# A change to a kernel

A Trainium2 kernel in raw Bass. Each change is traced through the code before it is run; then its result is given, and at the end why.

## The inputs

From the reference program:

~~~python
kernel_name = 'mk_adaln_ffn_d2_seqx_r8_da0e74'
~~~

The reference program's inputs, by name, type and shape:

~~~text
x: float32 [128, 32, 128]
fside_BxS_0: float32 [128, 32]
cond_1024: float32 [128, 128]
L0_ffn_gate_weight: float32 [8, 128]
L0_ffn_gate_bias: float32 [8]
L0_ffn_up_weights: float32 [8, 64, 128]
L0_ffn_down_weights: float32 [8, 128, 64]
L0_ffn_shared_up_weight: float32 [256, 128]
L0_ffn_shared_down_weight: float32 [128, 256]
L1_cond_Wz: float32 [256, 128]
L1_cond_bz: float32 [128]
L1_cond_Wr: float32 [256, 128]
L1_cond_br: float32 [128]
L1_cond_Wh: float32 [256, 128]
L1_cond_bh: float32 [128]
L1_cond_Wp: float32 [128, 128]
L1_cond_bp: float32 [128]
L1_ffn_ln1_w: float32 [128]
L1_ffn_ln1_b: float32 [128]
L1_ffn_w_qkv: float32 [128, 384]
L1_ffn_w_proj: float32 [128, 128]
L1_ffn_ln2_w: float32 [128]
L1_ffn_ln2_b: float32 [128]
L1_ffn_gate_w: float32 [128, 8]
L1_ffn_gate_b: float32 [8]
L1_ffn_w1: float32 [8, 128, 512]
L1_ffn_w2: float32 [8, 512, 128]
~~~

## The kernel

This version passes the check below. Parts that the changes do not touch are left out, as marked.

~~~python
import concourse.bass as bass
from concourse import mybir
from contextlib import ExitStack
F32 = mybir.dt.float32
BF16 = mybir.dt.bfloat16
I32 = mybir.dt.int32
ALU = mybir.AluOpType
ACT = mybir.ActivationFunctionType
AX = mybir.AxisListType
P = 128
B, N, D = 128, 32, 128
T = B * N
G = T // P
BG = P // N
MU, TOL, EPS, ITERS = 0.1, 1e-9, 1e-12, 31
class Memory:
    def __init__(self, nc, ctx):
        self.nc, self.ctx = nc, ctx
    def sb(self, name, shape, dt=F32):
        return self.ctx.enter_context(self.nc.sbuf_tensor(name, shape, dt))
    def ps(self, name, shape, dt=F32):
        return self.ctx.enter_context(self.nc.psum_tensor(name, shape, dt))
    def sem(self, name):
        return self.ctx.enter_context(self.nc.semaphore(name))
class Chain:
    def __init__(self, eng, sem, start=0):
        self.eng, self.sem, self.n = eng, sem, start
    def step(self, ins):
        ins.then_inc(self.sem, 1)
        self.n = self.n + 1
        self.eng.wait_ge(self.sem, self.n)
class Constants:
    def __init__(self, mem):
        self.ident = mem.sb("ident", [P, P])
        self.ones = mem.sb("ones", [P, P])
GROUPS_S = 4
TG = G // GROUPS_S
TI = TG // BG
def sinkhorn(nc, io, consts, K, KT, u_last, v_last, early, late, x_n):
    ident, ones = consts.ident, consts.ones
    NG, W, BW = GROUPS_S, T // GROUPS_S, TG * BG
    WIDE = 36
# ... lines 43 to 49 stand in the diff
        neg_tol = mem.sb("neg_tol", [P, 1])
# ... lines 51 to 57 stand in the diff
        ksum = mem.sb("ksum", [P, NG])
        r_blk = mem.sb("r_blk", [P, G, BG])
        u_pad = mem.sb("u_pad", [P, NG, BG, TI * WIDE])
# ... lines 61 to 63 left out
        inv_u = mem.sb("inv_u", [P, NG, TG])
        held_u = mem.sb("held_u", [P, NG, TG])
        u_hist = mem.sb("u_hist", [P, (ITERS + 3) * G])
# ... lines 67 to 76 stand in the diff
        ps_t = [t[:, 2 * D:2 * D + BW].rearrange("p (c i q) -> p c i q", c=BG, q=BG) for t in ps_g]
        ps_s = mem.ps("ps_sum", [P, 512])
        ps_k = [mem.ps(f"ps_k{k}", [P, HT * P]) for k in range(KBANKS)]
        s = {n: mem.sem("s_" + n) for n in ("made", "clear", "r_in", "c_in", "k_exp", "k_mm", "kt_done", "sums_mm", "summed",
                                            "floors", "diffed", "u_read", "judged", "overs", "v_kept", "held", "seen", "kdone")}
        v_mm, v_den, t_mm, v_ready, u_mm, turned, inv_done, u_kept = (
            mem.sem("s_" + n) for n in ("v_mm", "v_den", "t_mm", "v_ready", "u_mm", "turned", "inv_done", "u_kept"))
        u_ready = [mem.sem(f"s_u_ready{h}") for h in range(NG)]
        x_in = [mem.sem(f"s_x_in{k}") for k in range(HALVES)]
# ... lines 86 to 89 left out
        with nc.Block(no_gpsimd_drain=True) as block:
            @block.sync
            def _(sp):
# ... lines 93 to 115 left out
                sp.dma_start(late.w_qkv[:].rearrange("p k d -> p (k d)"), io["w_qkv"]).then_inc(late.loaded, 16)
                sp.dma_start(late.w_proj[:, 0:D], io["w_proj"]).then_inc(late.loaded, 16)
            @block.gpsimd
            def _(pool):
# ... lines 120 to 122 left out
                c.step(g.affine_select(out=ident[:], in_=ident[:], compare_op=ALU.not_equal, fill=1.0,
                                       base=0, pattern=[[-1, P]], channel_multiplier=1))
                v = own_batch[:].rearrange("p (b n) -> p b n", n=1)
                c.step(g.memset(own_batch[:], 1.0))
                c.step(g.affine_select(out=v, in_=v, compare_op=ALU.is_ge, fill=0.0, base=0,
                                       pattern=[[-N, BG], [0, 1]], channel_multiplier=1))
                c.step(g.affine_select(out=v, in_=v, compare_op=ALU.is_ge, fill=0.0, base=N - 1,
                                       pattern=[[N, BG], [0, 1]], channel_multiplier=-1))
# ... lines 131 to 138 left out
                for base in (0, -ABOVE):
                    c.step(g.affine_select(out=pick[:], in_=pick[:], compare_op=ALU.not_equal, fill=1.0, base=base,
                                           pattern=[[-1, BG], [-32, BG], [-BG, TI]], channel_multiplier=1))
# ... lines 142 to 150 stand in the diff
                with nc.gpsimd.Fori(0, NG * ITERS, NG) as i:
                    pool.wait_ge(u_kept, i + NG)
                    pool.wait_ge(s["u_read"], i + NG)
# ... lines 154 to 164 left out
            def _(act):
# ... lines 166 to 173 left out
                def judge_and_keep(i):
# ... lines 175 to 177 left out
                    fn(over[:, 1, :], over[:, 0, :], ACT.Relu, bias=neg_tol[:],
                       accum_out=moved[:].rearrange("p t h -> p (t h)")[:, bass.ds(i, 1)]).then_inc(s["judged"], NG)
                    act.wait_ge(s["judged"], i + NG)
# ... lines 181 to 193 left out
                act.wait_ge(s["made"], READY)
                judge_and_keep(0)
                with nc.scalar.Fori(NG, NG * ITERS, NG) as i:
# ... lines 197 to 200 left out
            def _(pe):
                mm = nc.tensor.matmul
                pe.wait_ge(s["made"], IDENT)
                for _ in range(8):
                    mm(ps_g[3][:, 0:P], ident[:], ident[:], start=True, stop=True)
# ... lines 206 to 213 left out
                def sums(h):
                    if h >= 1:
                        pe.wait_ge(s["summed"], h)
                    for i in range(TI):
                        for j in range(BG):
                            t = h * TG + j * TI + i
                            last = mm(ps_s[32 * j:32 * j + 32, 0:D], ones_pad[:, 32 * i:32 * i + 32], K[:, t * D:(t + 1) * D],
                                      start=i == 0, stop=i == TI - 1)
                    last.then_inc(s["sums_mm"], 1)
                def to_columns(h):
                    for i in range(TI):
                        for j in range(BG):
                            t = h * TG + j * TI + i
                            last = mm(ps_v[h][32 * j:32 * j + 32, :], u_pad[:, h, j, 32 * i:32 * i + 32], K[:, t * D:(t + 1) * D],
                                      start=i == 0, stop=i == TI - 1)
                    last.then_inc(v_mm, 1)
                def turn(h):
                    for q in range(4):
                        last = mm(ps_g[h][32 * q:32 * q + 32, 2 * D:2 * D + BW], den_v[:, h, 32 * q:32 * q + 32],
                                  pick[:].rearrange("p c j i -> p (c j i)"), start=True, stop=True)
                    last.then_inc(t_mm, 1)
                def to_rows(h):
                    for i in range(TI):
                        for c in range(BG):
                            b = c * G + h * TG + i * BG
# ... lines 239 to 245 stand in the diff
                    pe.wait_ge(v_den, i + 1)
                    turn(0)
                    pe.wait_ge(u_ready[3], i + 1)
                    to_columns(3)
                    pe.wait_ge(v_den, i + 2)
                    turn(1)
                    pe.wait_ge(v_den, i + 3)
                    turn(2)
                    pe.wait_ge(v_ready, i + 1)
                    to_rows(0)
                    pe.wait_ge(v_den, i + 4)
                    turn(3)
# ... lines 258 to 263 stand in the diff
                    transposed(2 * h + 1)
                    sums(h)
                    if h == NG - 1:
                        pe.wait_ge(v_den, 2)
                        turn(1)
                    pe.wait_ge(u_ready[h], 1)
                    to_columns(h)
                    if h == NG - 2:
                        pe.wait_ge(s["made"], READY)
# ... lines 273 to 278 left out
                pe.wait_ge(v_ready, 2)
                to_rows(1)
                pe.wait_ge(v_den, 4)
                turn(3)
# ... lines 283 to 295 stand in the diff
                v = nc.vector
                tt = v.tensor_tensor
                v.memset(u_pad[:], 0.0).then_inc(s["clear"], 1)
                v.memset(v_pad[:], 0.0).then_inc(s["clear"], 1)
                dve.wait_ge(s["made"], OWN)
                dve.wait_ge(s["clear"], 2)
                dve.wait_ge(s["r_in"], 16)
                for h in range(NG):
                    here = slice(h * TG, (h + 1) * TG)
                    tt(diagonal_u(h), r_t[:, here, None].broadcast_to([P, TG, BG]),
                       own_batch[:, None, :].broadcast_to([P, TG, BG]), ALU.mult).then_inc(u_ready[h], NG)
# ... lines 307 to 310 left out
                dve.wait_ge(s["made"], SIDED)
                def scaled(k):
                    ts = slice(k * HT, (k + 1) * HT)
                    dve.wait_ge(s["k_mm"], k + 1)
                    tt(KT[:].rearrange("p (q t n) -> p q t n", q=BG, n=N)[:, :, ts, :],
                       ps_k[k % KBANKS][:].rearrange("p (t q n) -> p q t n", q=BG, n=N),
                       c_t[:].rearrange("p (q t) -> p q t", q=BG)[:, :, ts, None].broadcast_to([P, BG, HT, N]),
                       ALU.mult).then_inc(s["kt_done"], 1)
                def lowest(h):
                    dve.wait_ge(s["sums_mm"], h + 1)
                    v.tensor_reduce(ksum[:, h:h + 1], ps_s[:, 0:D], AX.X, ALU.add).then_inc(s["summed"], 1)
                    dve.wait_ge(s["summed"], h + 1)
                    v.tensor_scalar(floor[:, h:h + 1], ksum[:, h:h + 1], EPS, side[:, 0:1], ALU.max, ALU.mult).then_inc(s["floors"], 1)
                def invert(h, i):
                    dve.wait_ge(t_mm, i + h + 1)
                    dve.wait_ge(s["v_kept"], i + NG)
                    v.reciprocal(diagonal_v(h), ps_t[h]).then_inc(v_ready, 1)
                def turn_back(h, i):
                    dve.wait_ge(u_mm, i + h + 1)
                    v.transpose(den_u[:, h, 0:D], ps_u[h]).then_inc(turned, 1)
                def inverse(h, i):
                    dve.wait_ge(turned, i + h + 1)
                    dve.wait_ge(u_kept, i + h + 1)
                    v.reciprocal(inv_u[:, h, :].rearrange("p (i q) -> p q i", q=BG),
                                 den_u[:, h, :].rearrange("p (q w) -> p q w", w=33)[:, :, 0:TG]
                                 .rearrange("p q (i a) -> p q i a", a=BG)[:, :, :, 0]).then_inc(inv_done, 1)
                def spread(h, i):
                    dve.wait_ge(inv_done, i + h + 1)
                    v.scalar_tensor_tensor(out=diagonal_u(h), in0=inv_u[:, h, :, None].broadcast_to([P, TG, BG]), scalar=1.0 / EPS,
                                           in1=r_blk[:, h * TG:(h + 1) * TG, :], op0=ALU.min, op1=ALU.mult).then_inc(u_ready[h], NG)
                def one_round(i):
                    invert(0, i)
                    invert(1, i)
                    invert(2, i)
                    finish(i)
                def finish(i):
                    turn_back(0, i)
                    invert(3, i)
                    inverse(0, i)
                    turn_back(1, i)
                    spread(0, i)
                    inverse(1, i)
                    turn_back(2, i)
                    spread(1, i)
                    inverse(2, i)
                    spread(2, i)
                    turn_back(3, i)
                    inverse(3, i)
                    spread(3, i)
                for h in range(NG):
                    scaled(2 * h)
                    scaled(2 * h + 1)
                    lowest(h)
                    if h >= NG - 2:
                        invert(h - NG + 2, 0)
# ... lines 366 to 380 stand in the diff
                              v_hist[:, bass.ds(k * B, B)].rearrange("p (g c w) -> p g c w", c=BG, w=TG))
                dve.wait_ge(u_kept, NG * ITERS + NG)
                v.tensor_copy(u_last[:], u_hist[:, bass.ds(k * G + G, G)])
class EarlyWeights:
    def __init__(self, mem):
# ... lines 386 to 395 left out
        self.gru_in = mem.sem("gru_in")
        self.ffn_in = mem.sem("ffn_in")
        self.gate_in = mem.sem("gate_in")
        self.pref = mem.sem("pref")
class LateWeights:
    COUNT = 6
    def __init__(self, mem):
        self.w_qkv = mem.sb("w_qkv", [P, 3, D])
# ... lines 404 to 412 left out
        self.loaded = mem.sem("late_in")
class Schedule:
    J, JR, STEPS = 6, 4, 4
    ORDER = (4, 5, 0, 1, 2, 3)
    QS = N // STEPS
    PAIRS = QS * J
# ... lines 419 to 422 left out
    def __init__(self):
        J, STEPS = self.J, self.STEPS
        self.shared = [self.ORDER[p % J] >= self.JR for p in range(self.PAIRS)]
# ... lines 426 to 428 left out
        for t in range(N):
            here = []
            for s in range(3 if t % 2 else 2):
                behind = (t + 1) // STEPS + 1
                due = [p for p in downs if p // J <= behind]
# ... lines 434 to 439 left out
        self.act_at = [[] for _ in range(N)]
        self.gate_at = [[] for _ in range(N)]
        self.add_at = [[] for _ in range(N)]
        self.late = []
        for t in range(N):
            for s, (what, p) in enumerate(self.slots[t]):
# ... lines 446 to 453 left out
                if what == "down" and p % J == J - 1:
                    self.add_at[t].append(p // J)
# ... lines 456 to 461 left out
        self.last_gate = [max(self.gates[p] for p in range(q * J, q * J + J) if not self.shared[p]) for q in range(self.QS)]
# ... lines 463 to 468 left out
def plan_ffn_gru(nc, io, consts, K, KT, u_last, v_last, pt_n, x_n, x1, ys, early, late, norm, xn_t, setup, tables):
    ident = consts.ident
    E, GE = 8, 4
    CH = 4
    W = 512
    CB = CH * BG
# ... lines 475 to 477 left out
    Z, R, C = range(3)
    S = Schedule()
    J, JR, STEPS, QS, ORDER = S.J, S.JR, S.STEPS, S.QS, S.ORDER
# ... lines 481 to 484 left out
    with ExitStack() as ctx:
        mem = Memory(nc, ctx)
# ... lines 487 to 518 left out
        LG = st.STEPS
# ... lines 520 to 527 left out
        u_turned, u_out, timed, u_mm, pt_ready, l_mm, scored, dve_s, cleared, w_turned, w_out0, w_out, w_back0, w_back1 = (
            mem.sem("p_" + n) for n in ("u_turned", "u_out", "timed", "u_mm", "pt_ready", "l_mm", "scored", "dve", "cleared",
# ... lines 530 to 539 left out
        h_mm, y_mm, relu_done, squared, gated, y_read = (
            mem.sem("f_" + n) for n in ("h_mm", "y_mm", "relu_done", "squared", "gated", "y_read"))
        r_mm, r_out, folded_mm = (mem.sem("r_" + n) for n in ("mm", "out", "folded"))
        ps_turn = (ps_h[0], ps_h[1], ps_y[0], ps_y[1])
        gates_mm, c_mm, p_mm, r_done, z_done, c_done, h_done, rh_done, y_done, own = (
            mem.sem("g_" + n) for n in ("gates_mm", "c_mm", "p_mm", "r_done", "z_done", "c_done", "h_done", "rh_done",
                                        "y_done", "own"))
        with nc.Block(no_gpsimd_drain=True) as block:
            @block.sync
            def _(sp):
# ... lines 550 to 578 left out
            def _(pool):
# ... lines 580 to 586 left out
                c.step(g.affine_select(out=block_mask[:], in_=block_mask[:], compare_op=ALU.is_ge, fill=0.0, base=0,
                                       pattern=[[-DK, J4], [-J4 * DK, R4]], channel_multiplier=1))
                c.step(g.affine_select(out=block_mask[:], in_=block_mask[:], compare_op=ALU.is_ge, fill=0.0,
                                       base=DK - 1, pattern=[[DK, J4], [J4 * DK, R4]], channel_multiplier=-1))
                c.step(g.memset(row_mask[:], 1.0))
                c.step(g.affine_select(out=row_mask[:], in_=row_mask[:], compare_op=ALU.is_ge, fill=0.0, base=0,
                                       pattern=[[-N, R4]], channel_multiplier=1))
                c.step(g.affine_select(out=row_mask[:], in_=row_mask[:], compare_op=ALU.is_ge, fill=0.0, base=N - 1,
                                       pattern=[[N, R4]], channel_multiplier=-1))
# ... lines 596 to 603 left out
                c.step(g.affine_select(out=setup.before[:], in_=setup.before[:], compare_op=ALU.is_ge, fill=0.0, base=-1,
                                       pattern=[[1, P]], channel_multiplier=-1))
# ... lines 606 to 626 left out
                for part in range(N // LG):
# ... lines 628 to 634 left out
                    ts = slice(part * LG, (part + 1) * LG)
                    six, gap, total, var = st.six[:, ts, :], st.gap[:, ts], st.total[:, ts], st.var[:, ts]
                    rough, scale, shift = st.rough[:, ts], st.scale[:, ts], st.shift[:, ts]
                    if part == N // LG - 1:
                        pool.wait_ge(st.powered, 1)
                        c.step(g.tensor_scalar(var, st.mean_var[:, :, 1], 1.0, LN_EPS, ALU.mult, ALU.add))
                        g.tensor_tensor(scale, var, st.half[:, ts], ALU.pow).then_inc(st.powered, 1)
# ... lines 642 to 659 left out
            def _(pe):
                mm = nc.tensor.matmul
# ... lines 662 to 674 left out
                def hidden(p):
# ... lines 676 to 679 left out
                    mm(ps_h[p % 2][:], up[:, j * P:(j + 1) * P], pt_n[:, q * W:(q + 1) * W], start=True, stop=True).then_inc(h_mm, 1)
                def output(p):
# ... lines 682 to 688 left out
                    mm(ps_y[q % 2][:], down[:, ORDER[k], :], held(p), start=k == 0, stop=k == J - 1).then_inc(y_mm, 1)
# ... lines 690 to 759 left out
                def turn_back(pair):
                    if pair == N // 2 - 1:
                        pe.wait_ge(st.level_last, 2)
                    else:
                        pe.wait_ge(st.level, 2 * pair + 2)
                    for k in range(2):
                        last = nc.tensor.transpose(back_at[pair][:, k * B:(k + 1) * B], st.xh[:, (2 * pair + k) % st.SLOTS, :], ident[:])
                    last.then_inc(st.b_mm, 1)
# ... lines 768 to 771 left out
                for t in range(N):
# ... lines 773 to 783 left out
                    mm(ps_r[:, 0:B], wh[:, R, :], h, start=False, stop=True).then_inc(gates_mm, 1)
                    mm(ps_c[0][:, B:2 * B], wh[:, Z, :], h, start=False, stop=True).then_inc(gates_mm, 1)
# ... lines 786 to 791 left out
                    mm(ps_c[1][:, 0:B], wh[:, C, :], rh[:], start=False, stop=True).then_inc(c_mm, 1)
                    if t >= 1:
                        pe.wait_ge(st.out, S.outs_before[t])
                        pe.wait_ge(st.f_out, t - 1)
                        for pair in S.backs_at.get(t, ()):
                            turn_back(pair)
# ... lines 798 to 803 left out
                    if k == STEPS - 1 and q < QS - 1:
                        pe.wait_ge(y_done, t + 1)
                        mm(ps_p[:, 0:B], wp[:], st.y[:, t % st.SLOTS, :], start=True, stop=True).then_inc(p_mm, 1)
                    ffn(slots[2:])
                def stay_warm(count):
                    for _ in range(count):
                        mm(ps_h[0][:, 0:P], ident[:], ident[:], start=True, stop=True)
                pe.wait_ge(r_out, 5)
                pe.wait_ge(st.out, TAIL // 2 - 2)
                stay_warm(4)
                turn_step(N - 1)
                turn_back(TAIL // 2 - 2)
                turn_back(TAIL // 2 - 1)
# ... lines 817 to 823 stand in the diff
                def rectify(p):
                    n = S.relus[p]
                    act.wait_ge(h_mm, p + 1)
# ... lines 827 to 869 left out
                for t in range(N):
                    q, k = divmod(t, STEPS)
                    act.wait_ge(gates_mm, t * 2 + 1)
                    fn(gate[:, R, :], ps_r[:, 0:B], ACT.Sigmoid, bias=bias[:, R:R + 1]).then_inc(r_done, 1)
# ... lines 874 to 903 left out
            def _(dve):
                v = nc.vector
                tt = v.tensor_tensor
                def gating(p):
                    q, k = divmod(p, J)
# ... lines 909 to 918 left out
                def add(q):
                    dve.wait_ge(y_mm, S.ys[q * J + J - 1])
# ... lines 921 to 1008 left out
                for t in range(N):
# ... lines 1010 to 1018 left out
                    tt(quarters(rh), quarters(gate[:, R, :]), h, ALU.mult).then_inc(rh_done, 1)
# ... lines 1020 to 1068 left out
class FirstNorm:
    STEPS = 4
    SLOTS = 8
    def __init__(self, mem):
# ... lines 1073 to 1084 left out
        self.f_mm, self.f_out, self.stats, self.own, self.powered, self.level, self.b_mm, self.out, self.y_kept = (
            mem.sem("n_" + n) for n in ("f_mm", "f_out", "stats", "own", "powered", "level", "b_mm", "out", "y_kept"))
        self.shifted, self.level_last = (mem.sem("n_" + n) for n in ("shifted", "level_last"))
class Setup:
    MASKS, RANKS, FILL, TABLES = 6, 10, 12, 19 + 8
    def __init__(self, mem):
# ... lines 1091 to 1095 left out
        self.before = mem.sb("before", [P, P], BF16)
# ... lines 1097 to 1104 left out
        self.eps_in, self.made, self.ones_in, self.carried = (
            mem.sem("t_" + n) for n in ("eps_in", "made", "ones_in", "carried"))
# ... lines 1107 to 1111 left out
TABLE = 32
# ... lines 1113 to 1117 left out
class Tables:
    def __init__(self, mem, sorted_x):
# ... lines 1120 to 1127 left out
        self.early_sent = mem.sem("early_sent")
        self.sent = mem.sem("sent")
        self.made = mem.sem("tables_made")
        self.filled = mem.sem("filled")
# ... lines 1132 to 1137 left out
        self.last = [f + k - 1 for f, k in zip(self.first, self.SIZES)]
def attend_route_experts(nc, io, consts, ys, xn_t, turned_x1, spare, rows, late, setup, tables, sorted_x, w1, w2, w_ready):
    ident, ones = consts.ident, consts.ones
    E = E_MOE
    CB = 8
    NC = B // CB
    GR = CB // BG
    J, R, DK = 4, 4, 8
    DE = DK + 1
    CT = CB * N
    A = CB * J
    SCALE = 1.0 / float(DK) ** 0.5
    S = RouteGroups()
# ... lines 1151 to 1153 left out
    w_qkv, w_proj, gate_b = late.w_qkv, late.w_proj, late.gate_b
    block_mask, row_mask, eps, vb, prefer = setup.block_mask, setup.row_mask, setup.eps, setup.vb, setup.prefer
    before, every, carry, carry_first, lane = setup.before, setup.every, setup.carry, setup.carry_first, setup.lane
# ... lines 1157 to 1170 left out
    with ExitStack() as ctx:
        mem = Memory(nc, ctx)
        head_mask = mem.sb("head_mask", [P, J])
# ... lines 1174 to 1179 stand in the diff
        most = mem.sb("most", [P, R, GR * J])
        prob = mem.sb("prob", [P, 2, GR * J, R, N])
        prob_t = mem.sb("prob_t", [P, GR, J, P])
        proj_t = mem.sb("proj_t", [P, D])
        inv = mem.sb("inv", [P, A])
        on = mem.sb("on", [P, 2, CT])
        o_t = mem.sb("o_t", [P, 2, CT])
# ... lines 1187 to 1215 left out
        past = mem.sb("past", [P, TABLE, E - 1])
# ... lines 1217 to 1222 left out
        base = mem.sb("base1", [P, TABLE])
        ps_s = mem.ps("ps_ss", [P, R, 512])
        ps_qk = mem.ps("ps_qk", [P, 2, CT])
        ps_v = mem.ps("ps_vv", [P, 512])
        ps_t = mem.ps("ps_pt", [P, J * P])
        ps_o = mem.ps("ps_o", [P, J * P])
        scores_view = ps_s[:, :, 0:CT].rearrange("p r (a k) -> p r a k", k=N)
        ps_ot = ps_v[:, CT:512]
        ps_x = (ps_qk[:].rearrange("p k n -> p (k n)"), ps_v)
        ps_h = (ps_s[:, 1, :], ps_s[:, 2, :])
        ps_y = (ps_s[:, 3, :], ps_o, ps_t)
        loaded = [mem.sem(f"m_loaded{k}") for k in range(SEMS)]
        stored = [mem.sem(f"m_stored{k}") for k in range(YBUFS)]
        xh_out, x_mm, x_out, w_early, w_near, h_mm, h_out, y_mm, r_out, y_out = (
            mem.sem("m_" + n) for n in ("xh_out", "x_mm", "x_out", "w_early", "w_near", "h_mm", "h_out", "y_mm", "r_out", "y_out"))
# ... lines 1238 to 1246 left out
        gate_out = ps_v[:, CT:CT + 8]
        mixed = ps_o[:, 0:A * DE].rearrange("p (a e) -> p a e", e=DE)
        names = ("qk_mm", "v_mm", "s_mm", "t_mm", "o_mm", "ot_mm", "p_mm", "r_mm",
                 "qk_out", "exp_done", "t_out", "ot_out", "rooted",
                 "max_done", "sub_done", "v_out", "on_done", "x2_done", "summed", "row_ends", "hot_done", "slots_done",
                 "own", "heads", "v_read", "scoring", "rows_made", "g_mm", "g_out")
        (qk_mm, v_mm, s_mm, t_mm, o_mm, ot_mm, p_mm, r_mm, qk_out, exp_done, t_out, ot_out,
         rooted, max_done, sub_done, v_out, on_done, x2_done, summed, row_ends, hot_done, slots_done,
         own, heads, v_read, scoring, rows_made, g_mm, g_out) = (mem.sem("t_" + n) for n in names)
# ... lines 1256 to 1259 left out
        ranked = ps_s[:, 0, CT:CT + (PAIR + 1) * E].rearrange("p (t e) -> p t e", e=E)
        with nc.Block(no_gpsimd_drain=True) as block:
            @block.sync
            def _(sp):
# ... lines 1264 to 1294 left out
            def _(pool):
# ... lines 1296 to 1312 left out
                def place_values(k):
# ... lines 1314 to 1316 left out
                    g.tensor_tensor(vb[:, k % 2].rearrange("p b j r e -> p (b j) r e")[:, :, :, 0:DK],
                                    vn[:, k % 2, :].rearrange("p (a d) -> p a d", d=DK)[:, :, None, :].broadcast_to([P, A, R, DK]),
                                    row_mask[:, None, :, None].broadcast_to([P, A, R, DK]), ALU.mult).then_inc(v_out, 1)
# ... lines 1320 to 1322 left out
                c.step(g.iota(rows[:, :, TOKEN], pattern=[[N, G]], base=0, channel_multiplier=1,
# ... lines 1324 to 1362 left out
            def _(pe):
                mm = nc.tensor.matmul
                def past(c, n):
                    return not isinstance(c, int) or c >= n
                def batches_of(c):
                    return xn_t[:, c * CB:(c + 1) * CB, :] if isinstance(c, int) else xn_t[:, bass.ds(c * CB, CB), :]
                def project(c, bank=ps_qk):
                    if past(c, 2) and not past(c, 3):
                        pe.wait_ge(qk_out, 1)
                    elif past(c, 2):
                        pe.wait_ge(qk_out, c)
                    mm(bank[:, 0, :], w_qkv[:, 0, :], batches_of(c), start=True, stop=True)
                    mm(bank[:, 1, :], w_qkv[:, 1, :], batches_of(c), start=True, stop=True).then_inc(qk_mm, 1)
                def values(c):
                    if past(c, 1):
                        pe.wait_ge(v_read, c)
                    if past(c, 3):
# ... lines 1380 to 1385 stand in the diff
                    pe.sem_inc(scoring, 1)
                    for n in range(CB * R):
                        g, q, r = n // 16, (n + n // 4) % 4, n % 4
                        b = g * BG + q
                        band = slice(32 * r, 32 * r + 32)
                        last = mm(ps_s[32 * q:32 * q + 32, r, g * P:(g + 1) * P], qs[band, b, :],
                                  km[band, b].rearrange("p j n -> p (j n)"), start=True, stop=True)
                    last.then_inc(s_mm, 1)
                def turn(c, k):
                    pe.wait_ge(exp_done, c + 1)
                    if past(c, 1):
                        pe.wait_ge(t_out, c * 2)
                    if past(c, 2):
                        pe.wait_ge(x2_done, c - 1)
                    for g, bank in enumerate((ps_t, ps_o)):
                        if g == 1 and not past(c, 1):
                            pe.wait_ge(g_out, 4)
                        if g == 1 and past(c, 1):
                            pe.wait_ge(on_done, c)
                        for j in range(J):
                            last = nc.tensor.transpose(bank[:, j * P:(j + 1) * P],
                                                       prob[:, k, g * J + j].rearrange("p r n -> p (r n)"), ident[:])
                        last.then_inc(t_mm, 1)
                def mix(c, k):
                    pe.wait_ge(t_out, c * 2 + 2)
                    pe.wait_ge(v_out, c + 1)
                    for g in range(GR):
                        for j in range(J):
                            for q in range(BG):
                                at = (g * J + j) * R * DE
                                last = mm(ps_o[32 * q:32 * q + 32, at:at + R * DE], prob_t[:, g, j, q * N:(q + 1) * N],
                                          vb[:, k, g * BG + q, j].rearrange("p r e -> p (r e)"), start=True, stop=True)
                    last.then_inc(o_mm, 1)
                def turn_output(c, k):
                    pe.wait_ge(on_done, c + 1)
                    if past(c, 1):
# ... lines 1422 to 1427 left out
                def project_output(c, k, i):
                    pe.wait_ge(state_in[k], i * 16)
                    pe.wait_ge(ot_out, c + 1)
                    if past(c, 1):
# ... lines 1432 to 1434 left out
                    for g in range(GR):
                        mm(ps_p[:, g * WIDE:(g + 1) * WIDE], o_t[:, k, g * P:(g + 1) * P], w_proj[:], start=True, stop=False)
                        last = mm(ps_p[:, g * WIDE:(g + 1) * WIDE], state[:, k, g * P:(g + 1) * P], late.turn_gate[:], start=False, stop=True)
                    last.then_inc(p_mm, 1)
                def rank(i):
# ... lines 1440 to 1442 left out
                    mm(ranked, ident[:], carry[:, None, :].broadcast_to([P, PAIR + 1, E]), start=True, stop=False)
                    mm(ranked[:, 0:PAIR, :], before[:], hot[:], start=False, stop=False)
                    for t in range(PAIR):
                        last = mm(ranked[:, t + 1:PAIR + 1, :], every[:], hot[:, t, None, :].broadcast_to([P, PAIR - t, E]),
                                  start=False, stop=t == PAIR - 1)
                    last.then_inc(r_mm, 1)
                def head(c, k, i):
                    if k == 0 and past(c, 2):
                        pe.wait_ge(sub_done, c)
                        rank(i)
                    if k == 1 and past(c, 3):
                        pe.wait_ge(slots_done, i + 1)
                    scores(c)
                    if past(c, 2):
                        turn_output(c - 2, k)
                    if past(c, 1):
                        turn(c - 1, 1 - k)
                    if not isinstance(c, int) or c + 1 < NC:
                        if not past(c, 1):
                            project(2)
                        elif past(c, 2):
                            project(c + 1)
                        values(c + 1)
                def tail(c, k, i):
                    if past(c, 2):
                        project_output(c - 2, k, i)
                    if past(c, 1):
                        mix(c - 1, 1 - k)
                def body(c, k, i):
                    head(c, k, i)
                    tail(c, k, i)
                pe.wait_ge(late.loaded, 16 * late.COUNT)
                pe.wait_ge(made, RANKS)
                project(0)
                values(0)
                mm(gate_out, consts.ones[:], late.gate_scaled[:], start=True, stop=True)
                nc.tensor.transpose(ps_o[:, 8:8 + D], w_proj[:, 0:D], ident[:]).then_inc(g_mm, 1)
                project(1, ps_second)
                body(0, 0, 0)
                pe.wait_ge(g_out, 2)
                mm(ps_o[:, WIDE:WIDE + 8], proj_t[:], late.turn_gate[:, D:WIDE], start=True, stop=True)
                mm(ps_o[:, WIDE + 8:WIDE + 16], consts.ones[:], late.gate_shift[:], start=True, stop=True).then_inc(g_mm, 1)
                body(1, 1, 0)
                head(2, 0, 1)
                with nc.tensor.Fori(1, NC // 2 - 1, 1) as i:
# ... lines 1488 to 1505 left out
                def up(d):
# ... lines 1507 to 1513 left out
                    for q in range(Q):
                        last = mm(ps_h[d % 2][:, q * P:(q + 1) * P], w1_near[:, d % NEAR, q * P:(q + 1) * P], x_t[:, d % 2, :],
                                  start=True, stop=True)
                    last.then_inc(h_mm, 1)
                def down(d, words):
# ... lines 1519 to 1522 left out
                    for q in range(Q):
                        last = mm(ps_y[d % len(ps_y)][:, 0:D], hid_t[:, d % 2, q, :], w2[:, bass.ds(at + q * D, D)],
# ... lines 1525 to 1530 left out
                for _ in range(4):
                    mm(ps_h[0][:, 0:P], ident[:], ident[:], start=True, stop=True)
# ... lines 1533 to 1550 left out
                    if d == 2:
                        rank(NC // 2 + 2)
            @block.scalar
            def _(act):
# ... lines 1555 to 1567 stand in the diff
                def rows_out(c):
                    act.wait_ge(p_mm, c + 1)
                    nc.scalar.copy(rows[:, 2 * c:2 * c + 2, 0:WIDE], ps_p.rearrange("p (t d) -> p t d", d=WIDE)).then_inc(x2_done, 1)
# ... lines 1571 to 1579 left out
                        nc.scalar.copy(prob_t[:, g].rearrange("p j n -> p (j n)"), bank[:]).then_inc(t_out, 1)
                def output(c):
                    act.wait_ge(ot_mm, c + 1)
# ... lines 1583 to 1589 stand in the diff
                    if c >= 2:
                        output(c - 2)
                    if c == 1:
                        heads_apart(2)
                    if c >= 1:
                        turned(c - 1)
                    if c != 1 and c + 1 < NC:
                        heads_apart(c + 1)
# ... lines 1598 to 1652 left out
            def _(dve):
                v = nc.vector
                tt, ts, stt = v.tensor_tensor, v.tensor_scalar, v.scalar_tensor_tensor
                c = Chain(dve, own)
                dve.wait_ge(made, 3)
# ... lines 1658 to 1663 stand in the diff
                def below_most(k):
                    dve.wait_ge(s_mm, k + 1)
                    if k >= 1:
                        dve.wait_ge(sub_done, k)
                    v.tensor_reduce(most[:], scores_view, AX.X, ALU.max).then_inc(max_done, 1)
# ... lines 1669 to 1671 left out
                    tt(prob[:, k % 2].rearrange("p a r n -> p r a n"), scores_view,
                       most[:, :, :, None].broadcast_to([P, R, GR * J, N]), ALU.subtract).then_inc(sub_done, 1)
# ... lines 1674 to 1682 left out
                def turn_values(k):
# ... lines 1684 to 1686 left out
                    v.transpose(vn[:, k % 2, :], ps_v[:, 0:CT]).then_inc(v_read, 1)
# ... lines 1688 to 1692 left out
                def moments(n):
# ... lines 1694 to 1700 left out
                    c.step(ts(var[:, gs], var[:, gs], 1.0 / D, LN_EPS, ALU.mult, ALU.add))
# ... lines 1702 to 1705 left out
                def choose(n):
# ... lines 1707 to 1712 left out
                    c.step(v.tensor_reduce(top[:, gs], logits[:, gs, :], AX.X, ALU.max))
                    c.step(tt(eq[:, gs, :], logits[:, gs, :], top[:, gs, None].broadcast_to(wide), ALU.is_equal))
                    c.step(tt(eq[:, gs, :], eq[:, gs, :], prefer[:, None, :].broadcast_to(wide), ALU.mult))
                    c.step(v.tensor_reduce(top[:, gs], eq[:, gs, :], AX.X, ALU.max))
                    tt(hot[:], eq[:, gs, :], top[:, gs, None].broadcast_to(wide), ALU.is_equal).then_inc(hot_done, 1)
                def place(n):
# ... lines 1719 to 1722 left out
                    with nc.allow_low_precision(reason="one nonzero term of each sum"):
                        v.tensor_reduce(tables.slot_i[:, gs], eq[:, gs, :], AX.X, ALU.add).then_inc(slots_done, 1)
# ... lines 1725 to 1750 left out
                c.step(ts(tiles_i[:], tiles_i[:], P.bit_length() - 1, None, ALU.logical_shift_right))
                c.step(v.tensor_copy(early_full[:], tiles_i[:]))
                c.step(v.tensor_tensor_scan(out=early_end[:, 1:1 + E], data0=ones[:, 0:E], data1=early_full[:], initial=0.0,
                                            op0=ALU.mult, op1=ALU.add))
                c.step(tt(past[:, early, :], early_end[:, None, 1:E].broadcast_to(wide),
# ... lines 1756 to 1764 left out
                with nc.allow_low_precision(reason="whole numbers below two to the power of 24"):
                    v.tensor_reduce(tables.early_packed_i[:], digits[:, early].rearrange("p (w k) -> p w k", k=PACK),
                                    AX.X, ALU.add).then_inc(tables.made, 1)
# ... lines 1768 to 1841 left out
                with nc.allow_low_precision(reason="whole numbers below two to the power of 24"):
                    v.tensor_reduce(tables.packed_i[:], digits[:].rearrange("p (w k) -> p w k", k=PACK),
                                    AX.X, ALU.add).then_inc(tables.made, 1)
# ... lines 1845 to 1863 left out
def adaln_ffn(nc, io):
    with ExitStack() as ctx:
# ... lines 1866 to 1875 left out
        w_ready = keep.sem("w_ready")
# ... lines 1877 to 1928 left out
~~~

## The check

Each version is built for the chip and then run in the instruction-level simulator with its race detector on. The run must end, and the outputs must be finite and agree with the reference within bounds. A version can fail by a data race, a semaphore race, a deadlock, NaN or inf, wrong values, a read of memory that it has not written, or a refusal by the build. The simulator fills memory that was never written with NaN and refuses most reads of bytes that still belong to an earlier tile.

## Change 1, to the kernel above

~~~diff
--- before.py
+++ after.py
@@ -43,7 +43,7 @@
     HT, KBANKS = TG // 2, 3
     HALVES = G // HT
     ABOVE = TI * BG
-    IDENT, OWN, PADDED, SIDED, READY = 2, 5, 8, 13, 21
+    IDENT, OWN, PADDED, SIDED, READY = 2, 5, 8, 13, 22
     with ExitStack() as ctx:
         mem = Memory(nc, ctx)
         own_batch = mem.sb("own_batch", [P, BG])
@@ -51,7 +51,7 @@
         side = mem.sb("side", [P, 1])
         floor = mem.sb("floor", [P, NG])
         ones_pad = mem.sb("ones_pad", [P, TI * WIDE])
-        rounds = mem.sb("rounds", [1, ITERS])
+        rounds = mem.sb("rounds", [1, ITERS + 1])
         pick = mem.sb("pick", [P, BG, BG, TI])
         c_t = mem.sb("c_t", [P, B])
         r_t = mem.sb("r_t", [P, G])
@@ -67,10 +67,9 @@
         v_hist = mem.sb("v_hist", [P, (ITERS + 2) * B])
         u_diff = mem.sb("u_diff", [P, G])
         over = mem.sb("over", [P, 2, G])
-        still = mem.sb("still", [1, 2, ITERS])
-        stop = mem.sb("stop", [1, 1])
+        still = mem.sb("still", [1, 2, ITERS + 1])
         stop_i = mem.sb("stop_i", [1, 1], I32)
-        moved = mem.sb("moved", [P, ITERS, NG])
+        moved = mem.sb("moved", [P, ITERS + 1, NG])
         ps_g = [mem.ps(f"ps_g{k}", [P, 512]) for k in range(NG)]
         ps_v = [t[:, 0:D] for t in ps_g]
         ps_u = [t[:, D:2 * D] for t in ps_g]
@@ -142,9 +141,10 @@
                 c.step(g.memset(u_hist[:, 0:G], 1.0))
                 c.step(g.memset(v_hist[:, 0:P], 0.0))
                 c.step(g.memset(neg_tol[:], -TOL))
-                c.step(g.iota(rounds[:], pattern=[[1, ITERS]], base=0, channel_multiplier=0,
+                c.step(g.iota(rounds[:], pattern=[[1, ITERS + 1]], base=0, channel_multiplier=0,
                               allow_small_or_imprecise_dtypes=True))
                 c.step(g.memset(ones[:], 1.0))
+                c.step(g.memset(moved[:, ITERS, :], 0.0))
                 g.iota(early.prefer[:], pattern=[[-1, 8]], base=8, channel_multiplier=0,
                        allow_small_or_imprecise_dtypes=True).then_inc(early.pref, 1)
                 pool.sem_inc(s["u_read"], NG)
@@ -239,7 +239,10 @@
                             last = mm(ps_u[h][32 * c:32 * c + 32, :], v_pad[:, h, c, 32 * i:32 * i + 32], KT[:, b * N:(b + BG) * N],
                                       start=i == 0, stop=i == TI - 1)
                     last.then_inc(u_mm, 1)
-                def one_round(i):
+                def overs():
+                    pe.wait_ge(s["judged"], NG * ITERS)
+                    mm(ps_s[0:1, 0:ITERS + 1], ones[:, 0:1], moved[:, :, 0], start=True, stop=True).then_inc(s["overs"], 1)
+                def one_round(i, last=False):
                     for h in range(NG - 1):
                         pe.wait_ge(u_ready[h], i + 1)
                         to_columns(h)
@@ -258,6 +261,8 @@
                     for h in range(1, NG):
                         pe.wait_ge(v_ready, i + h + 1)
                         to_rows(h)
+                        if last and h == 2:
+                            overs()
                 pe.wait_ge(s["made"], PADDED)
                 for h in range(NG):
                     transposed(2 * h)
@@ -283,13 +288,12 @@
                 for h in range(2, NG):
                     pe.wait_ge(v_ready, h + 1)
                     to_rows(h)
-                with nc.tensor.Fori(NG, NG * ITERS, 2 * NG) as i:
+                with nc.tensor.Fori(NG, NG * (ITERS - 2), 2 * NG) as i:
                     one_round(i)
                     one_round(i + NG)
-                pe.wait_ge(s["judged"], NG * ITERS)
-                mm(ps_s[0:1, 0:ITERS], ones[:, 0:1], moved[:, :, 0], start=True, stop=True).then_inc(s["overs"], 1)
-                pe.wait_ge(u_ready[0], NG * (ITERS + 1))
-                for _ in range(14):
+                one_round(NG * (ITERS - 2))
+                one_round(NG * (ITERS - 1), True)
+                for _ in range(8):
                     mm(ps_g[0][:, 0:P], ident[:], ident[:], start=True, stop=True)
             @block.vector
             def _(dve):
@@ -366,15 +370,28 @@
                 dve.wait_ge(s["clear"], 3)
                 invert(2, 0)
                 finish(0)
-                with nc.vector.Fori(NG, NG * ITERS, 2 * NG) as i:
+                with nc.vector.Fori(NG, NG * (ITERS - 2), 2 * NG) as i:
                     one_round(i)
                     one_round(i + NG)
+                one_round(NG * (ITERS - 2))
+                i = NG * (ITERS - 1)
+                for h in range(NG - 1):
+                    invert(h, i)
+                turn_back(0, i)
+                invert(NG - 1, i)
+                inverse(0, i)
+                turn_back(1, i)
+                inverse(1, i)
+                turn_back(2, i)
+                inverse(2, i)
                 c = Chain(dve, s["kdone"])
                 dve.wait_ge(s["overs"], 1)
-                c.step(v.tensor_scalar(still[:, 0, :], ps_s[0:1, 0:ITERS], 0.0, float(2 * ITERS), ALU.is_gt, ALU.mult))
+                c.step(v.tensor_scalar(still[:, 0, :], ps_s[0:1, 0:ITERS + 1], 0.0, float(2 * ITERS), ALU.is_gt, ALU.mult))
                 c.step(v.tensor_tensor(still[:, 1, :], still[:, 0, :], rounds[:], ALU.add))
-                c.step(v.tensor_reduce(stop[:], still[:, 1, :], AX.X, ALU.min))
-                c.step(v.tensor_scalar(stop_i[:], stop[:], float(ITERS), None, ALU.min))
+                with nc.allow_low_precision(reason="whole numbers below 100"):
+                    c.step(v.tensor_reduce(stop_i[:], still[:, 1, :], AX.X, ALU.min))
+                turn_back(NG - 1, i)
+                inverse(NG - 1, i)
                 k = v.value_load(stop_i[0:1, 0:1], min_val=0, max_val=ITERS)
                 dve.wait_ge(s["v_kept"], NG * ITERS + NG)
                 v.tensor_copy(v_last[:].rearrange("p (c g w) -> p g c w", g=NG, w=TG),
@@ -817,7 +834,7 @@
                 stay_warm(10)
                 turn_back(TAIL // 2)
                 turn_back(N // 2 - 1)
-                stay_warm(5)
+                stay_warm(2)
             @block.scalar
             def _(act):
                 fn = nc.scalar.activation
@@ -1174,6 +1191,7 @@
         warm = mem.sb("warm", [P, 1])
         qs = mem.sb("qs", [P, CB, N])
         state = mem.sb("state", [P, 2, GR * P])
+        first_heads = mem.sem("m_first_heads")
         state_in = [mem.sem(f"m_state_in{k}") for k in range(2)]
         km = mem.sb("km", [P, CB, J, N])
         vn = mem.sb("vn", [P, 2, CT])
@@ -1380,6 +1398,8 @@
                         pe.wait_ge(ot_out, c - 2)
                     mm(ps_v[:, 0:CT], w_qkv[:, 2, :], batches_of(c), start=True, stop=True).then_inc(v_mm, 1)
                 def scores(c):
+                    if not past(c, 1):
+                        pe.wait_ge(first_heads, 1)
                     pe.wait_ge(qk_out, c + 1)
                     if past(c, 1):
                         pe.wait_ge(sub_done, c)
@@ -1555,13 +1575,13 @@
                 fn = nc.scalar.activation
                 act.wait_ge(made, MASKS)
                 act.wait_ge(heads, 1)
-                def heads_apart(c):
+                def heads_apart(c, js=range(J)):
                     bank = ps_second if c == 1 else ps_qk
                     act.wait_ge(qk_mm, c + 1)
                     if c >= 1:
                         act.wait_ge(s_mm, c)
                     nc.scalar.copy(qs[:].rearrange("p b n -> p (b n)"), bank[:, 0, :])
-                    for j in range(J):
+                    for j in js:
                         last = fn(km[:, :, j, :], bank[:, 1, :].rearrange("p (b n) -> p b n", n=N), ACT.Copy,
                                   scale=head_mask[:, j:j + 1])
                     last.then_inc(qk_out, 1)
@@ -1583,7 +1603,7 @@
                     if c >= 2:
                         act.wait_ge(p_mm, c - 1)
                     nc.scalar.copy(o_t[:, c % 2, :], ps_ot).then_inc(ot_out, 1)
-                heads_apart(0)
+                heads_apart(0, range(J // 2))
                 act.wait_ge(g_mm, 1)
                 nc.scalar.copy(proj_t[:], ps_o[:, 8:8 + D]).then_inc(g_out, 1)
                 for c in range(NC):
@@ -1658,6 +1678,11 @@
                 v.tensor_reduce(head_mask[:], block_mask[:], AX.X, ALU.add).then_inc(heads, 1)
                 dve.wait_ge(ones_in, 1)
                 v.memset(hot[:], 0.0).then_inc(hot_done, IDLE)
+                dve.wait_ge(heads, 1)
+                dve.wait_ge(qk_mm, 1)
+                for j in range(J // 2, J):
+                    last = ts(km[:, :, j, :], ps_qk[:, 1, :].rearrange("p (b n) -> p b n", n=N), head_mask[:, j:j + 1], None, ALU.mult)
+                last.then_inc(first_heads, 1)
                 dve.wait_ge(g_mm, 1)
                 stt(late.turn_gate[:, D:WIDE], gate_out, -1.0 / D, late.gate_scaled[:], ALU.mult, ALU.add).then_inc(g_out, 1)
                 dve.sem_inc(slots_done, IDLE + 1)
~~~

### Trace

1. The diff, hunk by hunk.
- `READY` goes from 21 to 22.
- `rounds`, `still` and `moved` grow by one column; `stop` goes.
- Pool gains `memset(moved[:, ITERS, :], 0.0)`, a chained step on `made`.
- PE gains `overs()`, writing 32 columns of `ps_s`; `one_round` gains `last`.
- PE peels its last two rounds and drops the wait on `u_ready[0]`; warm-up is 8 matmuls into `ps_g[0]`.
- DVE peels its last two rounds, drops the last `spread` calls, and reduces straight into `stop_i`.
- `stay_warm(5)` becomes 2.
- New semaphore `first_heads`; PE waits for it in `scores(0)`.
- ACT's `heads_apart(0, range(J // 2))` makes only j = 0, 1.
- DVE makes `km` for j = 2, 3 from `ps_qk[:, 1, :]`.

2. Does `made` reach 22? The constants give 2, 5, 8 and 13; three `pick` steps make 16; `u_hist`, `v_hist`, `neg_tol`, `rounds` and `ones` make 21. This assumes that the unseen lines fit those constants. The new memset is 22. PE waits `READY` at h == 2 of its opening round, long before `overs()`. The memset writes flat columns 124 to 127 of `moved`, while ACT's `bass.ds(i, 1)` goes to 120 at most. No overlap.

3. The stopping index. `still` holds 62 or 0 plus the round number. Column 31 sums to 0, so it contributes 31 and the minimum cannot exceed `ITERS`; the old cap is reproduced. If column 4 is the first quiet one, the result is 4 as before. The operands are `[1, 32]` on both sides. The reduction writes small exact integers to int32 inside `allow_low_precision`. `value_load` follows the chain's wait for 3 on `kdone`.

4. Round counts with NG = 4 and ITERS = 31. `Fori(4, 116, 8)` takes i = 4, 12, ..., 108: 14 trips, rounds 1 to 28. The static rounds use 116 and 120, on PE and DVE alike. For i = 120 PE needs `u_ready[h]` of 121. The initial fill gives 4 and thirty earlier `spread` calls per h give 120, so 124 stands. The missing last `spread` starves only the removed wait for 128, as far as printed lines show.

5. Could `overs()` deadlock in the last round? PE does `to_rows(1)`, `to_rows(2)`, then waits `judged` for 124, then `to_rows(3)`. DVE has issued `invert(3)` before it waits for `overs`, so `to_rows(3)` is not held by it. The pool pass for i = 120 needs `u_kept` of 124. `inverse(3, 120)` waits for that same value before overwriting `inv_u`, so it counts the keeps of earlier rounds. In `judge_and_keep` the increment of `judged` comes near the top. The keeping code and the loop body of ACT are left out; printed counts show no cycle.

6. Does the final `u_kept` wait need the dropped `spread`? `inverse` carries the `u_kept` guard and `spread` does not, which fits a keep that reads `inv_u` after `inv_done`. All four last inverses remain, with `inverse(3)` after the chain. The reader itself is left out.

7. The warm-up writes `ps_g[0]`, the bank of `ps_u[0]`, without the old wait. Is `turn_back(0, 120)` finished reading? Before the warm-up PE passed `v_ready` of 124, raised by `invert(3, 120)`, which stands after `turn_back(0, i)` on DVE. The Trainium skill's PSUM page calls the VectorE queue strict FIFO; `invert(3)` finishing therefore leaves the transpose's reads behind it. ACT's reads of `ps_v[0]` ended before `turn(0)`, which waits `v_den`. `overs()` has the `ps_s` bank to itself, the last `lowest` having ended rounds earlier.

8. The split of the first heads: who writes `km`? ACT writes j = 0, 1 and DVE j = 2, 3, on disjoint bytes. DVE waits `heads`, so its scalar `head_mask` is ready; each `ts` has one PSUM tensor input and an SBUF output. PE's `scores(0)` waits both `first_heads` and `qk_out`. `heads_apart(1)` overwrites `km` only after `s_mm` of 1. Does `project(2)` overwrite `ps_qk` under DVE? It waits only `qk_out`, but `head(0)` calls it after `scores(0)`, where PE has passed `first_heads`. That hazard closes.

9. Do ACT and DVE access the same bank together? `ps_qk` is `[P, 2, CT]` with CT = 8 * 32 = 256, so 2 * 256 * 4 = 2048 bytes: exactly one bank, all four quadrants. ACT's path is `act.wait_ge(qk_mm, 1)`, then `copy(qs, bank[:, 0, :])`, then two activations from `bank[:, 1, :]`. DVE's path is `dve.wait_ge(qk_mm, 1)`, then two `ts` from `ps_qk[:, 1, :]`. Both are released by the same increment from `project(0)`.

10. Does anything separate them? DVE's other waits there are `made`, `ones_in` and `heads`; ACT's are `made` and `heads`. DVE does not wait for `qk_out`, and ACT does not wait for `first_heads`. PE joins both afterwards, which protects later writes, not these reads from each other. Before the change ACT alone read this bank here.

11. Are two reads harmless? The stored values do not change, so an ordinary read/write race is absent. The Trainium skill's PSUM page nevertheless states that two engines on one bank and quadrant collide, names ScalarE read with VectorE read, and reports wrong data and an error. Separating the bank's halves by column does not help. Whether this simulator's detector applies that rule to two reads is not shown. Elsewhere the code separates engines by bank: `pe.wait_ge(ot_out, c - 2)` precedes a write to `ps_v[:, 0:CT]`, although `ps_ot` uses the other columns.

12. The rest: `stay_warm(2)` only removes writes to `ps_h[0]`. DVE's new wait for `qk_mm` precedes its wait for `g_mm`, and PE's `project(0)` precedes the `g_mm` matmuls without needing those later DVE steps. No cycle.

13. Weighing: the peeled rounds and the zero column hold by their counts. The open fault is the pair of unordered reads of the one-bank `ps_qk`, released together by `qk_mm`. The forecast is a PSUM bank conflict there; the doubt is a detector that ignores two reads, in which case the version should pass.

Verdict before the run: it fails with a data race (chance of passing: 46 in 100).

### Result

The version failed with a data race.

~~~text
PsumBankConflict: PSUM bank conflict (core 0): Activation READ(ps_qk) and the earlier DVE READ(ps_qk) both use PSUM bank 4, partitions 0-31, and nothing orders them: the earlier instruction is DVE instruction #849 and engine Activation is only synchronized with DVE instructions through #846.
Prior Instruction I-8252 : DVE TensorScalarPtr out=[dt.float32@km_set+96:[[1024, 128], [128, 8], [1, 32]]] in=[dt.float32@ps_qk_set+256:[[512, 128], [1, 256]], dt.float32@head_mask_set+3:[[4, 128], [1, 1]]] op0=AluOpType.mult reverse0=False op1=AluOpType.bypass reverse1=False apply_transpose=False is_tensor_scalar_addr=False is_scalar_tensor_tensor=False is_tensor_tensor_scan=False negate_second_output=False  update:S[m_first_heads]++1
Current Instruction I-7411 : ACT TensorCopy wait:S[t_qk_mm]>=1 out=[dt.float32@qs_set:[[256, 128], [1, 256]]] in=[dt.float32@ps_qk_set:[[512, 128], [1, 256]]] 
~~~

## Trying a fix

Steps 9 to 11 found this: DVE instruction #849, the `ts` for j = 3, and ACT's `qs` copy both read bank 4, `ps_qk`, after only `qk_mm`. The repair here orders both readers; waiting for `qk_out` on DVE keeps the split and covers ACT's copy and activations.

~~~diff
--- before.py
+++ after.py
@@ -1681,4 +1681,5 @@
                 dve.wait_ge(heads, 1)
                 dve.wait_ge(qk_mm, 1)
+                dve.wait_ge(qk_out, 1)
                 for j in range(J // 2, J):
                     last = ts(km[:, :, j, :], ps_qk[:, 1, :].rearrange("p (b n) -> p b n", n=N), head_mask[:, j:j + 1], None, ALU.mult)
~~~

ACT raises `qk_out` on its j = 1 activation, after its copy, so DVE's reads follow all of ACT's. The second increment comes from `heads_apart(1)`, behind `s_mm`, which PE reaches only after `first_heads`, so it follows DVE's wait. ACT needs only `made`, `heads` and `qk_mm` for the first, so no cycle forms. `project(2)` still follows `first_heads`. A second fault in left-out lines is the remaining risk, and it weighs little. Chance of passing: 88 in 100.

The patched version passed the check.

The run confirms that ordering the two readers of `ps_qk` is enough for the check; the patched version was not run on a chip. The wait on `qk_out` cures the fault. It gives up the overlap between DVE's two `ts` and ACT's copy and two activations, while DVE still makes j = 2, 3. The wait on `qk_mm` before it is now redundant. The other hunks passed together, and no run tested one alone.

## Why change 1 failed

The rule is in the message and on the Trainium skill's PSUM page, which counts a ScalarE read against a VectorE read on one bank and quadrant as a collision that returns wrong data and status 1004. By that page, the two reads would collide on trn2 whenever they overlap in time. Before the change the bank had ACT as its one reader here, and `qk_out` kept PE's next write behind it.

The trace in hindsight. Steps 9 to 11 decided it, and they hold. The result settles step 11's doubt, "Whether this simulator's detector applies that rule to two reads is not shown": it does. Steps 2, 5 and 6 rested partly on left-out lines (the unseen `made` steps, ACT's keeping code, the reader of `inv_u`); the patched version keeps those edits and passes, so the simulator raises nothing there. The trace named no second fault, and the runs showed none.

To carry over. When work on a PSUM tensor is split between ScalarE and VectorE, work out which bank and which 32-partition quadrants each engine touches. Where they share a bank and a quadrant, look for a semaphore order between the two engines, directly or through a third, even if both only read and their columns are disjoint.
